# A change to a kernel

A Trainium2 kernel in raw Bass. Each change is traced through the code before it is run; then its result is given, and at the end why.

## The inputs

From the reference program:

~~~python
kernel_name = 'mk_seq_postln_d1_jaxref_r4_62a1d0'
~~~

The reference program's inputs, by name, type and shape:

~~~text
L0_attn_x: float32 [8, 512, 512]
L0_attn_in_proj_w: float32 [1536, 512]
L0_attn_in_proj_b: float32 [1536]
L0_attn_short_w: float32 [1536, 1, 3]
L0_attn_short_b: float32 [1536]
L0_attn_mlp_w0: float32 [64, 3]
L0_attn_mlp_b0: float32 [64]
L0_attn_sin_freq: float32 [1, 64]
L0_attn_mlp_w1: float32 [64, 64]
L0_attn_mlp_b1: float32 [64]
L0_attn_mlp_w2: float32 [64, 64]
L0_attn_mlp_b2: float32 [64]
L0_attn_mlp_w3: float32 [512, 64]
L0_attn_filter_bias: float32 [512]
L0_attn_out_proj_w: float32 [512, 512]
L0_attn_out_proj_b: float32 [512]
L0_ffn_wq_gate: int32 [1408, 512]
L0_ffn_s_gate: float32 [1408]
L0_ffn_wq_up: int32 [1408, 512]
L0_ffn_s_up: float32 [1408]
L0_ffn_wq_down: int32 [512, 1408]
L0_ffn_s_down: float32 [512]
~~~

## The kernel

This version passes the check below. Parts that the changes do not touch are left out, as marked.

~~~python
from contextlib import ExitStack
import concourse.bass as bass
from concourse import mybir
P = 128
NSEQ, L, D = 8, 512, 512
HID = 1408
TB = L // P
CB = D // P
HB = HID // P
TAPS = 3
ORDER = 64
HALVES = 2 * NSEQ
W = 2 * P
EPS = 1e-5
ZERO_POINT = 128.0
EXPONENT = 0x7F800000
LEAST_SCALE = 2.0 ** -40
HID_SHIFT = 2.0 ** 18
LEAST_SUM = 2.0 ** -60
INTO_RANGE = 2.0 ** -14
STAGES = 12
GROUP_OF_FLOAT = {0: 0, 1: 0, 2: 1, 3: 1, 4: 2, 5: 2, 7: 3, 8: 3, 9: 4, 10: 4, 11: 5, 12: 5}
GROUPS = 6
V, X1, X0 = 0, 1, 2
COLS = {V: 2, X1: 1, X0: 0}
MAGIC = 12582912.0
TWO_PI = 6.283185307179586
TWO_PI_HI = 6.28125
PI_BELOW = 3.1415925
# ... lines 30 to 35 left out
ALU = mybir.AluOpType
ACT = mybir.ActivationFunctionType
NFLOAT, NCODE, CODE_SLOTS, TEMPS = 17, 35, 5, 4
def unit(n, beat):
    m, q = (n - 4, HB - 2 + beat) if beat < 2 else (n - 3, beat - 2)
    return (m, q) if 0 <= m < HALVES else None
def before(m, q):
    return (m, q - 1) if q else (m - 1, HB - 1)
PAIRS_OF_BEAT = [[(0, 0)], [(0, 1), (0, 2)], [(0, 3)], [(1, 1)], [(1, 2)], [(1, 3)], [(2, 2)], [(2, 3)], [(3, 3)], [], []]
PROJECTION_OF_BEAT = {1: (0, V), 2: (0, X1), 3: (1, V), 4: (1, X1), 5: (0, X0), 6: (1, X0)}
INVERSE_OF_BEAT = {2: 0, 5: 1, 8: 2}
SPECTRUM_OF_BEAT = {0: (0, 1), 3: (2,), 6: (3,)}
LAST = HALVES - 1
BY_DMA = range(1, HALVES - 3)
BY_SQUARES = range(2, NSEQ)
SQUARE = 32
def shared(n, beat):
    ips, out, steps = n < HALVES, 0 <= n - 2 < HALVES, []
    if beat == 0 and 0 <= n - 3 < HALVES and n - 3 not in BY_DMA:
        steps += [("x2t", n - 3, 0), ("x2t", n - 3, 1)]
    if beat in (6, 7) and out:
        steps += [("op", n - 2, beat - 6)]
    if beat in PROJECTION_OF_BEAT and ips:
        steps += [("ip", n, *PROJECTION_OF_BEAT[beat])]
    if beat in (7, 8) and ips and n not in (1, 2):
        steps += [("tv", n, beat - 7)]
    if beat == 6 and n in (1, 2):
        steps += [("tv", n, 0), ("tv", n, 1)]
    if beat == 1 and out:
        steps += [("iv", n - 2, 3)]
    if beat in INVERSE_OF_BEAT and 1 <= n <= HALVES:
        steps += [("iv", n - 1, INVERSE_OF_BEAT[beat])]
    if beat in (9, 10) and n % 2 == 1 and n + 1 < HALVES and (n + 1) // 2 not in BY_SQUARES:
        steps += [("xt", (n + 1) // 2, 2 * (beat - 9) + b) for b in range(2)]
    if n % 2 == 1 and n + 1 < HALVES and beat == (6 if (n + 1) // 2 in BY_SQUARES else 8):
        steps += [("xs", (n + 1) // 2)]
    return steps
READER = {"ip": "conv", "iv": "y", "op": "ln1", "tv": "vsplit", "xt": "xsplit", "x2t": "x2split", "xs": "xscale"}
def readers(products):
    steps = []
    for kind, *at in products:
        steps += [(READER[kind], *at)]
        if kind == "ip" and at[2] == X1:
            steps += [("v1", at[0], at[1])]
    return steps
def beat_steps(n, beat):
    convs, out, ffn = 1 <= n <= HALVES, 0 <= n - 2 < HALVES, 0 <= n - 3 < HALVES
    done = 0 <= n - 4 < HALVES
    u = unit(n, beat)
    steps = []
    if u:
        steps += [("gu", *u)]
    earlier = shared(n, beat - 1) if beat else shared(n - 1, HB - 1)
# ... lines 89 to 143 left out
    if beat in (7, 8) and out:
# ... lines 145 to 147 left out
    if beat in (9, 10):
        steps += readers([p for p in shared(n, beat) if p[0] == "xt"])
    following = (n + 1) // 2
    if n % 2 == 1 and following in BY_SQUARES:
        if beat in (2, 3, 4, 5):
            steps += [("xmax", following, beat - 2), ("xturn", following, beat - 2)]
        if beat in (7, 8, 9, 10):
            steps += [("xsplit", following, beat - 7)]
    if n == 1 and beat == 6:
        steps += [("xmax", 1, tb) for tb in range(TB)]
    if beat == 10 and n - 2 in BY_DMA:
        steps += [("x2part", n - 2, 0), ("x2part", n - 2, 1), ("x2dma", n - 2)]
    if n % 2 == 0 and n // 2 + 1 in BY_SQUARES:
        if n == 2 and beat == 10:
            steps += [("xload", 2, kb) for kb in range(CB)]
        elif n > 2 and beat in (1, 3, 5, 7):
            steps += [("xload", n // 2 + 1, beat // 2)]
    return steps
STAGE_OF_BEAT = {0: (2, 3), 1: (4, 5, 6), 2: (7, 8), 3: (9, 10), 4: (11, 12), 5: (13, 14), 6: (15, ), 7: (16, )}
SCALED_IN_BEAT = {0: (1, 2), 1: (3,), 2: (4,), 4: (5,)}
SPEC_OF_BEAT = {(0, 6): 0, (0, 7): 1, (0, 8): 2, (1, 0): 3}
def group_steps(g):
    return [("wmax", k) for k in GROUP_OF_FLOAT if GROUP_OF_FLOAT[k] == g] + [("ws", g), ("wscale", g), ("wtaps", g)]
def setup_steps(n, beat):
    steps = []
    if n == 0:
        for g in SCALED_IN_BEAT.get(beat, ()):
            steps += group_steps(g)
        steps += {1: [("sin", 0), ("net", 1), ("arg", 1)], 2: [("sin", 1), ("arg", 2)], 3: [("net", 2), ("sin", 2)],
                  4: [("kmm", d) for d in range(TB)]}.get(beat, [])
        steps += [("stage", k) for k in STAGE_OF_BEAT.get(beat, ())]
    if (n, beat) in SPEC_OF_BEAT:
        steps += [("spec", SPEC_OF_BEAT[n, beat], r) for r in range(2)]
    first, after = ((beat - 5, beat - 4), (6 + (3 * beat) // 2, 6 + (3 * beat + 3) // 2),
                    (22 + (3 * beat) // 2, 22 + (3 * beat + 3) // 2))[n] if n < 3 else (NCODE, NCODE)
    return steps + [("code", k) for k in range(max(first, 0), min(after, NCODE))]
FILLING = {
    ("sin", 0): [("ip", 0, 0, 0)],
    ("ip", 0, 1, 1): [("ip", 0, 0, 2)],
    ("spec", 2, 1): [("conv", 0, 0, 2)],
    ("acc", 0, 0, 0, 1): [("conv", 0, 1, 2), ("code", 6), ("spec", 3, 1)],
    ("mul", 0, 1, 2, 0): [("conv", 1, 0, 0)],
    ("acc", 0, 1, 2, 1): [("conv", 1, 0, 1), ("v1", 1, 0), ("mul", 0, 0, 3, 0), ("acc", 0, 0, 3, 0), ("mul", 0, 0, 3, 1),
        ("acc", 0, 0, 3, 1), ("conv", 1, 1, 0), ("mul", 0, 2, 2, 0), ("acc", 0, 2, 2, 0), ("mul", 0, 2, 2, 1),
        ("acc", 0, 2, 2, 1), ("y", 0, 0)],
    ("conv", 1, 1, 1): [("fw", 0, 2)],
    ("iv", 0, 1): [("code", 12), ("y", 0, 1), ("z", 0, 0)],
    ("acc", 0, 1, 3, 0): [("conv", 1, 0, 2)],
    ("acc", 0, 1, 3, 1): [("mul", 0, 2, 3, 0), ("mul", 0, 2, 3, 1), ("code", 15)],
    ("z", 0, 1): [("code", 16)],
# ... lines 198 to 231 left out
EMPTYING = {
# ... lines 233 to 247 left out
def moved(steps, follows):
    out, gone = [], {s for group in follows.values() for s in group}
    for s in steps:
        if s not in gone:
            out += [s, *follows.get(s, ())]
    assert len(out) == len(steps)
    return out
def program():
    steps = [(kind, 0, tb) for tb in range(TB) for kind in ("xt", "xmax")] + [("xs", 0), ("xscale", 0)]
    steps += [("wmax", 0), ("wmax", 1), ("ws", 0), ("wscale", 0), ("stage", 0), ("stage", 1)]
    steps += [("xsplit", 0, tb) for tb in range(TB)] + [("wtaps", 0), ("net", 0), ("arg", 0), ("bias", ), ("scales", )]
    for n in range(HALVES + 4):
        for beat in range(HB):
            now = beat_steps(n, beat)
            at = next((k for k, s in enumerate(now) if s[0] == "mul"), len(now)) if n in (1, 2) else len(now)
            steps += now[:at] + setup_steps(n, beat) + now[at:]
    return moved(steps, {**FILLING, **EMPTYING})
def count(steps, *kinds):
    return {s: k for k, s in enumerate(s for s in steps if s[0] in kinds)}
def build(nc, x, win, wout, wg, wu, wd, fwd, shifted, inv, decay, z_pos, w0, w1, w2, w3, net_cols, fbias,
          conv_w, conv_cols, gate_cols, up_cols, down_row, out_row, identity, out):
    ctx = ExitStack()
    with ctx:
        def sb(name, shape, dt):
            return ctx.enter_context(nc.sbuf_tensor(name, shape, dt))
        def sem(name):
            return ctx.enter_context(nc.semaphore(name))
        steps = program()
        use = count([s for s in steps if s != ("xs", 0)], "xt", "ip", "tv", "iv", "op", "x2t", "xs")
        convs = count(steps, "conv")
        made = count(steps, "mul", "ln2")
        temp = {s: k for k, s in enumerate(s for s in steps if s[0] == "ln2" or s[0] == "mul" and (s[2] or s[4]))}
# ... lines 280 to 289 left out
        taps = sb("taps", [P, 12, TAPS], F32)
# ... lines 291 to 294 left out
        net = sb("net", [P, 4], F32)
        more_stages = sb("more_stages", [P, STAGES - TB, D], F32)
        ones = sb("ones", [P, P], F32)
        x_stat, w_stat = sb("x_stat", [P, 2, TB + 1], F32), sb("w_stat", [P, GROUPS, 3], F32)
        x_inv, x_scale = (sb(f"x_{n}", [P, 2], F32) for n in ("inv", "scale"))
        w_inv, w_scale = (sb(f"w_{n}", [P, GROUPS], F32) for n in ("inv", "scale"))
        taps_w, taps_x = sb("taps_w", [P, 12, TAPS], F32), sb("taps_x", [P, 2, 12, TAPS], F32)
        minus_half = sb("minus_half", [P, 2], F32)
        xstage = sb("xstage", [P, TB, D], F32)
# ... lines 304 to 321 left out
        gate_up = [ctx.enter_context(nc.psum_tensor(f"gate_up{n}", [P, 2, W], F32)) for n in range(2)]
        down = [ctx.enter_context(nc.psum_tensor(f"down{n}", [P, D], F32)) for n in range(2)]
        spectrum = [ctx.enter_context(nc.psum_tensor(f"spectrum{n}", [P, 2, W], F32)) for n in range(2)]
        bank = [ctx.enter_context(nc.psum_tensor(f"bank{n}", [P, D], F32)) for n in range(2)]
# ... lines 326 to 328 left out
        ones_set, x_max, w_max = sem("ones_set"), sem("x_max"), sem("w_max")
        sums_done, sums_read, x_step, w_step = sem("sums_done"), sem("sums_read"), sem("x_step"), sem("w_step")
        x_scaled, w_scaled, taps_set, w_lo_done = sem("x_scaled"), sem("w_scaled"), sem("taps_set"), sem("w_lo_done")
# ... lines 332 to 336 left out
        stage_hi, stage_used, code_done = sem("stage_hi"), sem("stage_used"), sem("code_done")
        bias_step, half_set, table_set = sem("bias_step"), sem("half_set"), sem("table_set")
        net_mm, net_step, net_sin = sem("net_mm"), sem("net_step"), sem("net_sin")
        k_mm, k_done, filt_mm, filt_done = sem("k_mm"), sem("k_done"), sem("filt_mm"), sem("filt_done")
        bank_ready, spectrum_ready = sem("bank_ready"), sem("spectrum_ready")
        gate_up_ready, down_done = sem("gate_up_ready"), sem("down_done")
        bank_read, made_done = [sem(f"bank_read{n}") for n in range(4)], sem("made_done")
# ... lines 344 to 353 left out
        def f32(ap):
            return ap.bitcast(F32)
        def flat(ap):
            return ap.rearrange("p a b -> p (a b)")
        def rows(kb):
            return slice(kb * P, (kb + 1) * P)
        floats = []
# ... lines 361 to 368 left out
        for kb in range(CB):
            floats.append((wout[rows(kb), :], wout_hi[:, kb, :], wout_lo[:, kb, :]))
        def float_slot(k):
            cols = floats[k][0].shape[-1]
            slot = x2[:, k % STAGES, :] if k % STAGES < TB else more_stages[:, k % STAGES - TB, :]
            if len(floats[k][0].shape) == 3:
                return slot[:, :2 * cols].rearrange("p (a c) -> p a c", a=2)
            return slot[:, :cols]
# ... lines 377 to 394 left out
        arg = tmp[:, 0, 0, :].rearrange("p (a b) -> p a b", a=2)
        turns = tmp[:, 1, 0, :].rearrange("p (a b) -> p a b", a=2)
        def half_of(k):
            return slice(k * ORDER, (k + 1) * ORDER)
        filter_banks = [down[0][:, :], down[1][:, :], flat(spectrum[0][:, :, :]), flat(spectrum[1][:, :, :])]
        first_sums = filter_banks[3]
        wide_ring = [bank[0][:, :], bank[1][:, :], flat(gate_up[0][:, :, :]), flat(gate_up[1][:, :, :])]
        wide_uses = use["x2t", 0, 0]
        bank_index = [k % 4 if k < wide_uses else (k - wide_uses) % 2 for k in range(len(use))]
        def bank_of(k):
            return wide_ring[bank_index[k]]
        def last_use(index, k):
            return max((n for n in range(k) if bank_index[n] == index), default=None)
        def read_of(k):
            return bank_read[bank_index[k]], bank_index[:k + 1].count(bank_index[k])
        def row_tile(m, b):
            return (xstage if m >= HALVES - 2 else x2)[:, pair_block(m, b), :]
        def temp_of(step):
            return tmp[:, temp[step] % TEMPS, :, :]
        def z_of(n, i):
            if n % 2 == 0:
                return za_hi[:, :, rows(i)], za_lo[:, :, rows(i)]
            return zb_hi[:, i % 2, :, :], zb_lo[:, i % 2, :, :]
        def by_squares(s):
            return min(max(s - BY_SQUARES[0], 0), len(BY_SQUARES))
        def x_blocks(s):
            return TB * by_squares(s) + s - by_squares(s)
        def turned_block(kb):
            return xstage[:, kb - 1, :] if kb else turned[:, :]
        def by_dma(m):
            return min(max(m - BY_DMA[0], 0), len(BY_DMA))
        def pair_block(m, b):
            return 2 * (m % 2) + b
# ... lines 428 to 445 left out
            def load_float(k):
                if k >= STAGES:
                    sp.wait_ge(w_lo_done, k - STAGES + 1)
                sp.dma_start(float_slot(k), floats[k][0]).then_inc(staged[k % STAGES], 16)
            def load_code(k):
                src, cols, _ = codes[k]
                n = k % CODE_SLOTS
                if k == 3:
                    sp.wait_ge(net_mm, 3)
                elif k >= CODE_SLOTS:
                    sp.wait_ge(code_done, k - CODE_SLOTS + 1)
                sp.dma_start(code_slots[n][:, :cols].bitcast(I32), src).then_inc(code_in[n], 16)
# ... lines 458 to 530 left out
        def _(act):
            A = nc.scalar.activation
# ... lines 533 to 543 left out
            for kind, *at in steps:
                if kind == "stage":
                    k, = at
                    act.wait_ge(staged[k % STAGES], 16 * (k // STAGES) + 16)
                    if k in GROUP_OF_FLOAT:
                        g = GROUP_OF_FLOAT[k]
                        act.wait_ge(w_scaled, g + 1)
                        A(floats[k][1], float_slot(k), ACT.Copy, scale=w_scale[:, g:g + 1]).then_inc(stage_hi, 1)
                    else:
                        A(floats[k][1], float_slot(k), ACT.Copy).then_inc(stage_hi, 1)
                elif kind == "sin":
                    layer, = at
                    act.wait_ge(net_step, 6 * (layer + 1))
                    A(arg, arg, ACT.Sin).then_inc(net_sin, 1)
                elif kind == "spec":
                    d, r = at
                    act.wait_ge(filt_mm, 2 * d + r + 1)
                    A(filt[:, d, r, :], filter_banks[(2 * d + r) % 2], ACT.Copy).then_inc(filt_done, 1)
                elif kind == "code":
                    k, = at
# ... lines 564 to 587 left out
                elif kind == "conv":
# ... lines 589 to 592 left out
                    if t == V and n > 0:
                        act.wait_ge(bank_ready, use["tv", n - 1, 1] + 1)
                    elif t == X1:
                        act.wait_ge(v1_done, 2 * n + c)
# ... lines 597 to 599 left out
                        act.wait_ge(z_lo_done, TB * (n - 1))
                    if n == 0 and c == 0:
                        act.wait_ge(bias_step, 6)
                    act.wait_ge(taps_set, 3 * n + t + 1 if n < 2 else GROUPS + n // 2)
                    dst = (cv[:, c, :], cx1[:, :], cx0[:, 2 * (n % 2) + c, :])[t]
                    for a, b in ((0, 1), (1, 2), (2, L)):
                        last = A(dst[:, a:b], bank_of(k)[:, a:b], ACT.Identity, scale=taps_x[:, n // 2 % 2, q, 2:3],
                                 bias=conv_bias[:, min(a, 2), q:q + 1])
                    last.then_inc(tap2_done, 1)
                elif kind == "vsplit":
                    n, jp = at
                    k = use["tv", n, jp]
                    act.wait_ge(bank_ready, k + 1)
                    if n > 0:
                        act.wait_ge(spectrum_ready, TB * (n - 1) + 2 * jp + 2)
# ... lines 615 to 665 left out
        def _(pool):
            G = nc.gpsimd
            G.memset(minus_half[:, :], -0.5).then_inc(half_set, 1)
            G.memset(ones[:, :], 1.0).then_inc(ones_set, 1)
            G.memset(x_stat[:, :, :], LEAST_SUM).then_inc(ones_set, 1)
            G.memset(w_stat[:, :, :], LEAST_SUM).then_inc(ones_set, 1)
            for kind, *at in steps:
                if kind == "stage":
                    k, = at
                    _, hi, lo = floats[k]
                    if k not in GROUP_OF_FLOAT:
                        pool.wait_ge(stage_hi, k + 1)
                        G.tensor_tensor(lo, float_slot(k), f32(hi), ALU.subtract).then_inc(stage_used, 1)
                elif kind == "v1":
                    n, c = at
                    for which in (V, X1):
                        pool.wait_ge(*read_of(use["ip", n, c, which]))
                    G.tensor_tensor(cv[:, c, :], cv[:, c, :], cx1[:, :], ALU.mult).then_inc(v1_done, 1)
                elif kind == "acc":
                    n, j, i, part = at
                    first, second = ("mul", n, j, i, 0), ("mul", n, j, i, 1)
                    if part == 0 and j:
                        pool.wait_ge(made_done, made[first] + 1)
                        pool.wait_ge(temp_added, temp["mul", n, j - 1, i, 1] + 1)
                        G.tensor_tensor(acc[:, i, :, :], acc[:, i, :, :], temp_of(first), ALU.add).then_inc(temp_added, 1)
                    elif part:
                        pool.wait_ge(made_done, made[second] + 1)
                        if j:
                            pool.wait_ge(temp_added, temp[first] + 1)
                        t = temp_of(second)
                        G.tensor_tensor(acc[:, i, 0, :], acc[:, i, 0, :], t[:, 1, :], ALU.subtract)
                        G.tensor_tensor(acc[:, i, 1, :], acc[:, i, 1, :], t[:, 0, :], ALU.add).then_inc(temp_added, 1)
                elif kind == "z":
                    n, i = at
                    h = n % 2
                    hi, lo = z_of(n, i)
                    pool.wait_ge(z_hi_done, TB * n + i + 1)
                    G.tensor_tensor(lo, cx0[:, 2 * h:2 * h + 2, rows(i)], f32(hi), ALU.subtract).then_inc(z_lo_done, 1)
                elif kind == "resid":
                    m, b = at
                    tb = pair_block(m, b)
                    if m >= HALVES - 2:
                        pool.wait_ge(x_in[tb], 16 * x_blocks(NSEQ) + 16)
                    else:
                        pool.wait_ge(res_in[tb], 16 * (m // 2 + 1))
                    if m == 0:
                        pool.wait_ge(late_in, 32)
                    G.tensor_tensor(row_tile(m, b), row_tile(m, b), out_bias[:, :], ALU.add).then_inc(res_biased, 1)
                elif kind == "x2add" and at[0] < LAST:
                    m, b = at
                    pool.wait_ge(made_done, made["ln2", m, b] + 1)
                    G.tensor_tensor(row_tile(m, b), row_tile(m, b), flat(temp_of(("ln2", m, b))), ALU.add).then_inc(temp_added, 1)
                elif kind == "var":
                    w, m = at
                    pool.wait_ge(ln_var[w], m + 1)
                    pool.wait_ge(ln_done[w], 2 * m)
                    G.tensor_tensor(rstd[:, w, :], var_eps[:, w, :], minus_half[:, :], ALU.pow).then_inc(ln_rstd[w], 1)
        @block.vector
        def _(dve):
            Vv = nc.vector
            TT, STT, TS = Vv.tensor_tensor, Vv.scalar_tensor_tensor, Vv.tensor_scalar
            Vv.memset(flat(hid[:, :, :]), 0.0).then_inc(zeros_set, 1)
            def greatest(out_ap, src):
                return Vv.tensor_reduce(out_ap, src, axis=mybir.AxisListType.X, op=ALU.max, apply_absolute_value=True)
            for kind, *at in steps:
                if kind == "xmax":
# ... lines 732 to 734 left out
                    dve.wait_ge(x_in[tb], 16 * x_blocks(s + 1))
                    greatest(x_stat[:, s % 2, tb:tb + 1], xstage[:, tb, :]).then_inc(x_max, 1)
                elif kind == "wmax":
                    k, = at
                    g = GROUP_OF_FLOAT[k]
                    dve.wait_ge(staged[k % STAGES], 16 * (k // STAGES) + 16)
                    part = sum(GROUP_OF_FLOAT.get(n) == g for n in range(k))
                    greatest(w_stat[:, g, part:part + 1], flat(float_slot(k))).then_inc(w_max, 1)
                elif kind == "xscale":
                    s, = at
                    least, scale = x_inv[:, s % 2:s % 2 + 1], x_scale[:, s % 2:s % 2 + 1]
                    if s == 0:
                        dve.wait_ge(sums_done, 1)
                        Vv.tensor_reduce(least, first_sums[:, :TB + 1], axis=mybir.AxisListType.X, op=ALU.add)\
                            .then_inc(sums_read, 1)
                        dve.wait_ge(sums_read, 1)
                    else:
                        k = use["xs", s]
                        dve.wait_ge(bank_ready, k + 1)
                        Vv.tensor_reduce(least, bank_of(k)[:, :TB + 1], axis=mybir.AxisListType.X, op=ALU.add)\
                            .then_inc(bank_read[bank_index[k]], 1)
                        dve.wait_ge(*read_of(k))
                    TS(least.bitcast(I32), least.bitcast(I32), EXPONENT, None, ALU.bitwise_and).then_inc(x_step, 1)
                    dve.wait_ge(x_step, 2 * s + 1)
                    TS(least, least, INTO_RANGE, None, ALU.mult).then_inc(x_step, 1)
                    dve.wait_ge(x_step, 2 * s + 2)
                    Vv.reciprocal(scale, least).then_inc(x_scaled, 1)
                    if s:
                        TS(taps_x[:, s % 2, :, :], taps_w[:, :, :], least, None, ALU.mult).then_inc(taps_set, 1)
                elif kind == "wscale":
                    g, = at
                    least, scale = w_inv[:, g:g + 1], w_scale[:, g:g + 1]
                    dve.wait_ge(sums_done, g + 2)
                    Vv.tensor_reduce(least, first_sums[:, 8 * g + 8:8 * g + 11], axis=mybir.AxisListType.X, op=ALU.add)\
                        .then_inc(sums_read, 1)
                    dve.wait_ge(sums_read, g + 2)
                    TS(least.bitcast(I32), least.bitcast(I32), EXPONENT, None, ALU.bitwise_and).then_inc(w_step, 1)
                    dve.wait_ge(w_step, 3 * g + 1)
                    TS(least, least, INTO_RANGE, None, ALU.mult).then_inc(w_step, 1)
                    dve.wait_ge(w_step, 3 * g + 2)
                    Vv.reciprocal(scale, least).then_inc(w_scaled, 1)
                elif kind == "stage" and at[0] in GROUP_OF_FLOAT:
                    k, = at
                    g = GROUP_OF_FLOAT[k]
                    dve.wait_ge(stage_hi, k + 1)
                    STT(out=floats[k][2], in0=float_slot(k), scalar=w_scale[:, g:g + 1], in1=floats[k][1],
                        op0=ALU.mult, op1=ALU.subtract).then_inc(w_lo_done, 1)
                elif kind == "wtaps":
                    g, = at
                    q = COLS[g % 3] * CB + 2 * (g // 3)
                    if g == 0:
                        dve.wait_ge(taps_in, 32)
                    TS(taps_w[:, q:q + 2, :], taps[:, q:q + 2, :], w_inv[:, g:g + 1], None, ALU.mult).then_inc(w_step, 1)
                    dve.wait_ge(w_step, 3 * g + 3)
                    TS(taps_x[:, 0, q:q + 2, :], taps_w[:, q:q + 2, :], x_inv[:, 0:1], None, ALU.mult).then_inc(taps_set, 1)
                elif kind == "bias":
                    dve.wait_ge(taps_in, 32)
                    done = 0
                    for row, tap, base in ((0, 2, in_out_bias[:, 1, :]), (1, 1, conv_bias[:, 0, :]), (2, 0, conv_bias[:, 1, :])):
                        TT(conv_bias[:, row, :], in_out_bias[:, 0, :], taps[:, :, tap], ALU.mult).then_inc(bias_step, 1)
                        dve.wait_ge(bias_step, done + 1)
                        TT(conv_bias[:, row, :], conv_bias[:, row, :], base, ALU.add).then_inc(bias_step, 1)
                        dve.wait_ge(bias_step, done + 2)
                        done += 2
                elif kind == "scales":
# ... lines 800 to 966 left out
                elif kind == "hmul":
# ... lines 968 to 970 left out
                    STT(out=hid[:, k % 2, :], in0=gate_up[k % 2][:, 1, :], scalar=hid_scale[:, q:q + 1], in1=hid[:, k % 2, :],
                        op0=ALU.mult, op1=ALU.mult).then_inc(h_done, 1)
                elif kind == "hlo":
                    m, q = at
                    k = HB * m + q
                    dve.wait_ge(h_hi_done, k + 1)
                    TT(hid_lo[:, k % 2, :], hid[:, k % 2, :], hid_hi[:, k % 2, :], ALU.subtract).then_inc(h_lo_done, 1)
        @block.tensor
        def _(pe):
            mm = nc.tensor.matmul
            def three(out_ap, terms):
                last, n = None, len(terms)
                for k, (ah, al, bh, bl) in enumerate(terms):
                    mm(out_ap, ah, bh, start=k == 0, stop=False)
                    mm(out_ap, ah, bl, start=False, stop=False)
                    last = mm(out_ap, al, bh, start=False, stop=k == n - 1)
                return last
            def free_bank(k):
                last = last_use(bank_index[k], k)
                if last is not None:
                    pe.wait_ge(*read_of(last))
                return bank_of(k)
            for kind, *at in steps:
# ... lines 994 to 1005 left out
                elif kind == "kmm":
                    d, = at
                    if d == 0:
                        pe.wait_ge(net_sin, 3)
                        pe.wait_ge(w3_in, 32)
                    if d == TB - 1:
                        pe.wait_ge(sums_read, GROUPS + 1)
                    mm(filter_banks[d], arg[half_of(d // 2), d % 2, :], out_bias[half_of(d // 2), :], start=True, stop=True).then_inc(k_mm, 1)
                elif kind == "spec":
                    d, r = at
                    if d == 0:
                        pe.wait_ge(k_done, TB + 1)
                        pe.wait_ge(decay_in, 16 * (TB + 3))
                    if 2 * d + r >= 2:
# ... lines 1020 to 1025 left out
                elif kind == "ip":
                    n, c, t = at
                    k = use["ip", n, c, t]
                    dst = free_bank(k)
                    if n < 2:
                        pe.wait_ge(w_lo_done, 2 * (3 * n + t) + 2)
                    if n % 2 == 0 and (c, t) == (0, V):
                        if n // 2 in BY_SQUARES:
                            pe.wait_ge(x_lo_done, TB * by_squares(n // 2) + TB)
                        else:
                            pe.wait_ge(*read_of(use["xt", n // 2, TB - 1]))
                    at0 = COLS[t] * D + (2 * (n % 2) + c) * P
                    cs = slice(at0, at0 + P)
                    three(dst[:, :], [(win_hi[:, kb, cs], win_lo[:, kb, cs], xT_hi[:, kb, :], xT_lo[:, kb, :])
                                      for kb in range(CB)]).then_inc(bank_ready, 1)
                elif kind == "xt":
                    s, tb = at
                    k = use["xt", s, tb]
# ... lines 1044 to 1047 left out
                    for c in range(CB):
                        last = nc.tensor.transpose(dst[:, rows(c)], xstage[:, tb, rows(c)], ident[:, :])
                    last.then_inc(bank_ready, 1)
                elif kind == "xs":
                    s, = at
                    dst, done = (first_sums, sums_done) if s == 0 else (free_bank(use["xs", s]), bank_ready)
                    pe.wait_ge(x_max, TB * (s + 1))
                    mm(dst[:, :TB + 1], ones[:, :], x_stat[:, s % 2, :], start=True, stop=True).then_inc(done, 1)
                elif kind == "ws":
                    g, = at
                    pe.wait_ge(w_max, 2 * g + 2)
                    mm(first_sums[:, 8 * g + 8:8 * g + 11], ones[:, :], w_stat[:, g, :], start=True, stop=True)\
                        .then_inc(sums_done, 1)
                elif kind == "tv":
                    n, jp = at
                    k = use["tv", n, jp]
                    dst = free_bank(k)
                    pe.wait_ge(v1_done, 2 * n + 2)
                    for j in range(2):
                        for c in range(2):
                            last = nc.tensor.transpose(dst[:, (2 * j + c) * P:(2 * j + c + 1) * P], cv[:, c, rows(2 * jp + j)],
                                                       ident[:, :])
                    last.then_inc(bank_ready, 1)
                elif kind == "fw":
                    n, j = at
                    k = TB * n + j
                    pe.wait_ge(*read_of(use["tv", n, j // 2]))
                    if k >= 2:
                        pe.wait_ge(made_done, made["mul", n - (j < 2), (j + 2) % 4, 3, 1] + 1)
                    else:
                        pe.wait_ge(k_done, TB + 1)
                        pe.wait_ge(stage_used, 1)
                    for r in range(2):
                        last = three(spectrum[k % 2][:, r, :], [(fwd_hi[:, rows(r)], fwd_lo[:, rows(r)], vT_hi[:, j, :],
                                                                 vT_lo[:, j, :])])
                    last.then_inc(spectrum_ready, 1)
# ... lines 1084 to 1154 left out
    cos, sin = np.cos(angle), np.sin(angle)
# ... lines 1156 to 1158 left out
    inv = np.concatenate([cos.T / P, -sin.T / P], axis=1)
# ... lines 1160 to 1169 left out
    def columns(v, n):
        return v.reshape(n, P).T
# ... lines 1172 to 1184 left out
ORDER_OF_ARGUMENTS = ["x", "win", "wout", "wg", "wu", "wd", "fwd", "shifted", "inv", "decay", "z_pos", "w0", "w1", "w2",
                      "w3", "net_cols", "fbias", "conv_w", "conv_cols", "gate_cols", "up_cols", "down_row", "out_row",
                      "identity"]
def kernel(**inputs):
    import concourse.bacc as _bacc
    from concourse import mybir as _mybir
    from concourse.bass_utils import run_bass_kernel_spmd as _run
    arrays = {**shape_constants(), **layouts(inputs)}
    nc = _bacc.Bacc("TRN2", target_bir_lowering=False, num_devices=1, dynamic_dma_scratch_size=1024)
    args = [nc.dram_tensor(f"in_{n}", arrays[n].shape, _mybir.dt.from_np(arrays[n].dtype), kind="ExternalInput").ap()
            for n in ORDER_OF_ARGUMENTS]
    out = nc.dram_tensor("out", (NSEQ * L, D), _mybir.dt.float32, kind="ExternalOutput").ap()
    build(nc, *args, out)
    r = _run(nc, [{f"in_{n}": arrays[n] for n in ORDER_OF_ARGUMENTS}], core_ids=[0])
    return r.results[0]["out"].reshape(NSEQ, L, D)
~~~

## The check

Each version is built for the chip and then run in the instruction-level simulator with its race detector on. The run must end, and the outputs must be finite and agree with the reference within bounds. A version can fail by a data race, a semaphore race, a deadlock, NaN or inf, wrong values, a read of memory that it has not written, or a refusal by the build. The simulator fills memory that was never written with NaN and refuses most reads of bytes that still belong to an earlier tile.

## Change 1, to the kernel above

~~~diff
--- before.py
+++ after.py
@@ -21,6 +21,7 @@
 STAGES = 12
 GROUP_OF_FLOAT = {0: 0, 1: 0, 2: 1, 3: 1, 4: 2, 5: 2, 7: 3, 8: 3, 9: 4, 10: 4, 11: 5, 12: 5}
 GROUPS = 6
+SETS = ((0,), (1, 2), (3, 4, 5))
 V, X1, X0 = 0, 1, 2
 COLS = {V: 2, X1: 1, X0: 0}
 MAGIC = 12582912.0
@@ -63,12 +64,12 @@
         steps += [("tv", n, 0), ("tv", n, 1)]
     if beat == 1 and out:
         steps += [("iv", n - 2, 3)]
+    if beat == 5 and n % 2 == 1 and n + 1 < HALVES:
+        steps += [("xs", (n + 1) // 2)]
     if beat in INVERSE_OF_BEAT and 1 <= n <= HALVES:
         steps += [("iv", n - 1, INVERSE_OF_BEAT[beat])]
     if beat in (9, 10) and n % 2 == 1 and n + 1 < HALVES and (n + 1) // 2 not in BY_SQUARES:
         steps += [("xt", (n + 1) // 2, 2 * (beat - 9) + b) for b in range(2)]
-    if n % 2 == 1 and n + 1 < HALVES and beat == (6 if (n + 1) // 2 in BY_SQUARES else 8):
-        steps += [("xs", (n + 1) // 2)]
     return steps
 READER = {"ip": "conv", "iv": "y", "op": "ln1", "tv": "vsplit", "xt": "xsplit", "x2t": "x2split", "xs": "xscale"}
 def readers(products):
@@ -150,11 +151,13 @@
     following = (n + 1) // 2
     if n % 2 == 1 and following in BY_SQUARES:
         if beat in (2, 3, 4, 5):
-            steps += [("xmax", following, beat - 2), ("xturn", following, beat - 2)]
+            steps += [("xturn", following, beat - 2)]
         if beat in (7, 8, 9, 10):
             steps += [("xsplit", following, beat - 7)]
-    if n == 1 and beat == 6:
-        steps += [("xmax", 1, tb) for tb in range(TB)]
+    if n == 3 and beat in (1, 2, 3, 4):
+        steps += [("xmax", 2, beat - 1)]
+    if n % 2 == 0 and n // 2 + 1 in BY_SQUARES and n > 2 and beat in (4, 6, 8, 10):
+        steps += [("xmax", n // 2 + 1, (beat - 4) // 2)]
     if beat == 10 and n - 2 in BY_DMA:
         steps += [("x2part", n - 2, 0), ("x2part", n - 2, 1), ("x2dma", n - 2)]
     if n % 2 == 0 and n // 2 + 1 in BY_SQUARES:
@@ -163,26 +166,29 @@
         elif n > 2 and beat in (1, 3, 5, 7):
             steps += [("xload", n // 2 + 1, beat // 2)]
     return steps
-STAGE_OF_BEAT = {0: (2, 3), 1: (4, 5, 6), 2: (7, 8), 3: (9, 10), 4: (11, 12), 5: (13, 14), 6: (15, ), 7: (16, )}
-SCALED_IN_BEAT = {0: (1, 2), 1: (3,), 2: (4,), 4: (5,)}
+STAGE_OF_BEAT = {2: (4, 5, 6), 6: (7, 8), 7: (9, 10, 11, 12), 8: (13, 14), 9: (15, 16)}
 SPEC_OF_BEAT = {(0, 6): 0, (0, 7): 1, (0, 8): 2, (1, 0): 3}
-def group_steps(g):
-    return [("wmax", k) for k in GROUP_OF_FLOAT if GROUP_OF_FLOAT[k] == g] + [("ws", g), ("wscale", g), ("wtaps", g)]
 def setup_steps(n, beat):
     steps = []
     if n == 0:
-        for g in SCALED_IN_BEAT.get(beat, ()):
-            steps += group_steps(g)
-        steps += {1: [("sin", 0), ("net", 1), ("arg", 1)], 2: [("sin", 1), ("arg", 2)], 3: [("net", 2), ("sin", 2)],
+        steps += {1: [("net", 1), ("arg", 1)], 2: [("sin", 1), ("arg", 2)], 3: [("net", 2), ("sin", 2)],
                   4: [("kmm", d) for d in range(TB)]}.get(beat, [])
+        if beat == 5:
+            steps += [("wmax", k) for k in range(7, 13)]
+        elif beat == 6:
+            steps += [("ws", 2), ("wscale", 2), ("wtaps", 2)]
         steps += [("stage", k) for k in STAGE_OF_BEAT.get(beat, ())]
+        if beat == 6:
+            steps += [("scales", )]
     if (n, beat) in SPEC_OF_BEAT:
         steps += [("spec", SPEC_OF_BEAT[n, beat], r) for r in range(2)]
     first, after = ((beat - 5, beat - 4), (6 + (3 * beat) // 2, 6 + (3 * beat + 3) // 2),
                     (22 + (3 * beat) // 2, 22 + (3 * beat + 3) // 2))[n] if n < 3 else (NCODE, NCODE)
     return steps + [("code", k) for k in range(max(first, 0), min(after, NCODE))]
 FILLING = {
-    ("sin", 0): [("ip", 0, 0, 0)],
+    ("wmax", 5): [("ip", 0, 0, 0)],
+    ("wscale", 1): [("ip", 0, 1, 0)],
+    ("vsplit", 0, 0): [("xmax", 1, tb) for tb in range(TB)],
     ("ip", 0, 1, 1): [("ip", 0, 0, 2)],
     ("spec", 2, 1): [("conv", 0, 0, 2)],
     ("acc", 0, 0, 0, 1): [("conv", 0, 1, 2), ("code", 6), ("spec", 3, 1)],
@@ -191,7 +197,7 @@
         ("acc", 0, 0, 3, 1), ("conv", 1, 1, 0), ("mul", 0, 2, 2, 0), ("acc", 0, 2, 2, 0), ("mul", 0, 2, 2, 1),
         ("acc", 0, 2, 2, 1), ("y", 0, 0)],
     ("conv", 1, 1, 1): [("fw", 0, 2)],
-    ("iv", 0, 1): [("code", 12), ("y", 0, 1), ("z", 0, 0)],
+    ("iv", 0, 1): [("code", 12), ("xscale", 1), ("y", 0, 1), ("z", 0, 0)],
     ("acc", 0, 1, 3, 0): [("conv", 1, 0, 2)],
     ("acc", 0, 1, 3, 1): [("mul", 0, 2, 3, 0), ("mul", 0, 2, 3, 1), ("code", 15)],
     ("z", 0, 1): [("code", 16)],
@@ -254,8 +260,11 @@
     return out
 def program():
     steps = [(kind, 0, tb) for tb in range(TB) for kind in ("xt", "xmax")] + [("xs", 0), ("xscale", 0)]
-    steps += [("wmax", 0), ("wmax", 1), ("ws", 0), ("wscale", 0), ("stage", 0), ("stage", 1)]
-    steps += [("xsplit", 0, tb) for tb in range(TB)] + [("wtaps", 0), ("net", 0), ("arg", 0), ("bias", ), ("scales", )]
+    steps += [("wmax", 0), ("wmax", 1), ("ws", 0), ("net", 0), ("xsplit", 0, 0), ("xsplit", 0, 1), ("wscale", 0)]
+    steps += [("xsplit", 0, 2), ("xsplit", 0, 3), ("stage", 0), ("stage", 1), ("bias", )]
+    steps += [("wmax", k) for k in range(2, 6)] + [("ws", 1), ("arg", 0), ("sin", 0), ("wtaps", 0), ("wscale", 1)]
+    steps += [("stage", 2), ("stage", 3), ("wtaps", 1)]
+    steps += [("xmax", 1, tb) for tb in range(TB)]
     for n in range(HALVES + 4):
         for beat in range(HB):
             now = beat_steps(n, beat)
@@ -273,7 +282,7 @@
         def sem(name):
             return ctx.enter_context(nc.semaphore(name))
         steps = program()
-        use = count([s for s in steps if s != ("xs", 0)], "xt", "ip", "tv", "iv", "op", "x2t", "xs")
+        use = count(steps, "xt", "ip", "tv", "iv", "op", "x2t")
         convs = count(steps, "conv")
         made = count(steps, "mul", "ln2")
         temp = {s: k for k, s in enumerate(s for s in steps if s[0] == "ln2" or s[0] == "mul" and (s[2] or s[4]))}
@@ -295,9 +304,9 @@
         net = sb("net", [P, 4], F32)
         more_stages = sb("more_stages", [P, STAGES - TB, D], F32)
         ones = sb("ones", [P, P], F32)
-        x_stat, w_stat = sb("x_stat", [P, 2, TB + 1], F32), sb("w_stat", [P, GROUPS, 3], F32)
+        x_stat, w_stat = sb("x_stat", [P, 2, TB + 1], F32), sb("w_stat", [P, 3, 2, 3], F32)
         x_inv, x_scale = (sb(f"x_{n}", [P, 2], F32) for n in ("inv", "scale"))
-        w_inv, w_scale = (sb(f"w_{n}", [P, GROUPS], F32) for n in ("inv", "scale"))
+        w_inv, w_scale = (sb(f"w_{n}", [P, 3, 2], F32) for n in ("inv", "scale"))
         taps_w, taps_x = sb("taps_w", [P, 12, TAPS], F32), sb("taps_x", [P, 2, 12, TAPS], F32)
         minus_half = sb("minus_half", [P, 2], F32)
         xstage = sb("xstage", [P, TB, D], F32)
@@ -398,6 +407,19 @@
             return slice(k * ORDER, (k + 1) * ORDER)
         filter_banks = [down[0][:, :], down[1][:, :], flat(spectrum[0][:, :, :]), flat(spectrum[1][:, :, :])]
         first_sums = filter_banks[3]
+        def of_group(g, per_group):
+            return per_group[:, COLS[g % 3], g // 3:g // 3 + 1]
+        def of_set(which, per_group):
+            kinds, h = ((slice(2, 3), 0), (slice(0, 2), 0), (slice(0, 3), 1))[which]
+            return per_group[:, kinds, h:h + 1]
+        def by_kind(all_taps):
+            return all_taps.rearrange("p (t h c) k -> p t h (c k)", t=3, h=2)
+        def sums_of_set(which):
+            return first_sums[:, 16 * which + 16:16 * which + 16 + 3 * len(SETS[which])].rearrange("p (a b) -> p a b", b=3)
+        def row_sums(s):
+            return first_sums[:, :TB + 1] if s == 0 else bank_of(use["iv", 2 * s - 2, 1])[:, W:W + TB + 1]
+        def sums_before(s):
+            return len(SETS) + s if s else 0
         wide_ring = [bank[0][:, :], bank[1][:, :], flat(gate_up[0][:, :, :]), flat(gate_up[1][:, :, :])]
         wide_uses = use["x2t", 0, 0]
         bank_index = [k % 4 if k < wide_uses else (k - wide_uses) % 2 for k in range(len(use))]
@@ -547,8 +569,8 @@
                     act.wait_ge(staged[k % STAGES], 16 * (k // STAGES) + 16)
                     if k in GROUP_OF_FLOAT:
                         g = GROUP_OF_FLOAT[k]
-                        act.wait_ge(w_scaled, g + 1)
-                        A(floats[k][1], float_slot(k), ACT.Copy, scale=w_scale[:, g:g + 1]).then_inc(stage_hi, 1)
+                        act.wait_ge(w_scaled, 1 + sum(g >= first[0] for first in SETS[1:]))
+                        A(floats[k][1], float_slot(k), ACT.Copy, scale=of_group(g, w_scale)).then_inc(stage_hi, 1)
                     else:
                         A(floats[k][1], float_slot(k), ACT.Copy).then_inc(stage_hi, 1)
                 elif kind == "sin":
@@ -600,7 +622,7 @@
                         act.wait_ge(z_lo_done, TB * (n - 1))
                     if n == 0 and c == 0:
                         act.wait_ge(bias_step, 6)
-                    act.wait_ge(taps_set, 3 * n + t + 1 if n < 2 else GROUPS + n // 2)
+                    act.wait_ge(taps_set, 1 if n == 0 and t == V else 2 if n == 0 else 3 if n == 1 else len(SETS) + n // 2)
                     dst = (cv[:, c, :], cx1[:, :], cx0[:, 2 * (n % 2) + c, :])[t]
                     for a, b in ((0, 1), (1, 2), (2, L)):
                         last = A(dst[:, a:b], bank_of(k)[:, a:b], ACT.Identity, scale=taps_x[:, n // 2 % 2, q, 2:3],
@@ -739,21 +761,13 @@
                     g = GROUP_OF_FLOAT[k]
                     dve.wait_ge(staged[k % STAGES], 16 * (k // STAGES) + 16)
                     part = sum(GROUP_OF_FLOAT.get(n) == g for n in range(k))
-                    greatest(w_stat[:, g, part:part + 1], flat(float_slot(k))).then_inc(w_max, 1)
+                    greatest(w_stat[:, COLS[g % 3], g // 3, part:part + 1], flat(float_slot(k))).then_inc(w_max, 1)
                 elif kind == "xscale":
                     s, = at
                     least, scale = x_inv[:, s % 2:s % 2 + 1], x_scale[:, s % 2:s % 2 + 1]
-                    if s == 0:
-                        dve.wait_ge(sums_done, 1)
-                        Vv.tensor_reduce(least, first_sums[:, :TB + 1], axis=mybir.AxisListType.X, op=ALU.add)\
-                            .then_inc(sums_read, 1)
-                        dve.wait_ge(sums_read, 1)
-                    else:
-                        k = use["xs", s]
-                        dve.wait_ge(bank_ready, k + 1)
-                        Vv.tensor_reduce(least, bank_of(k)[:, :TB + 1], axis=mybir.AxisListType.X, op=ALU.add)\
-                            .then_inc(bank_read[bank_index[k]], 1)
-                        dve.wait_ge(*read_of(k))
+                    dve.wait_ge(sums_done, sums_before(s) + 1)
+                    Vv.tensor_reduce(least, row_sums(s), axis=mybir.AxisListType.X, op=ALU.add).then_inc(sums_read, 1)
+                    dve.wait_ge(sums_read, sums_before(s) + 1)
                     TS(least.bitcast(I32), least.bitcast(I32), EXPONENT, None, ALU.bitwise_and).then_inc(x_step, 1)
                     dve.wait_ge(x_step, 2 * s + 1)
                     TS(least, least, INTO_RANGE, None, ALU.mult).then_inc(x_step, 1)
@@ -762,31 +776,31 @@
                     if s:
                         TS(taps_x[:, s % 2, :, :], taps_w[:, :, :], least, None, ALU.mult).then_inc(taps_set, 1)
                 elif kind == "wscale":
-                    g, = at
-                    least, scale = w_inv[:, g:g + 1], w_scale[:, g:g + 1]
-                    dve.wait_ge(sums_done, g + 2)
-                    Vv.tensor_reduce(least, first_sums[:, 8 * g + 8:8 * g + 11], axis=mybir.AxisListType.X, op=ALU.add)\
-                        .then_inc(sums_read, 1)
-                    dve.wait_ge(sums_read, g + 2)
+                    which, = at
+                    least, scale = of_set(which, w_inv), of_set(which, w_scale)
+                    dve.wait_ge(sums_done, which + 2)
+                    Vv.tensor_reduce(least, sums_of_set(which), axis=mybir.AxisListType.X, op=ALU.add).then_inc(sums_read, 1)
+                    dve.wait_ge(sums_read, which + 2)
                     TS(least.bitcast(I32), least.bitcast(I32), EXPONENT, None, ALU.bitwise_and).then_inc(w_step, 1)
-                    dve.wait_ge(w_step, 3 * g + 1)
+                    dve.wait_ge(w_step, 3 * which + 1)
                     TS(least, least, INTO_RANGE, None, ALU.mult).then_inc(w_step, 1)
-                    dve.wait_ge(w_step, 3 * g + 2)
+                    dve.wait_ge(w_step, 3 * which + 2)
                     Vv.reciprocal(scale, least).then_inc(w_scaled, 1)
                 elif kind == "stage" and at[0] in GROUP_OF_FLOAT:
                     k, = at
                     g = GROUP_OF_FLOAT[k]
                     dve.wait_ge(stage_hi, k + 1)
-                    STT(out=floats[k][2], in0=float_slot(k), scalar=w_scale[:, g:g + 1], in1=floats[k][1],
+                    STT(out=floats[k][2], in0=float_slot(k), scalar=of_group(g, w_scale), in1=floats[k][1],
                         op0=ALU.mult, op1=ALU.subtract).then_inc(w_lo_done, 1)
                 elif kind == "wtaps":
-                    g, = at
-                    q = COLS[g % 3] * CB + 2 * (g // 3)
-                    if g == 0:
+                    which, = at
+                    if which == 0:
                         dve.wait_ge(taps_in, 32)
-                    TS(taps_w[:, q:q + 2, :], taps[:, q:q + 2, :], w_inv[:, g:g + 1], None, ALU.mult).then_inc(w_step, 1)
-                    dve.wait_ge(w_step, 3 * g + 3)
-                    TS(taps_x[:, 0, q:q + 2, :], taps_w[:, q:q + 2, :], x_inv[:, 0:1], None, ALU.mult).then_inc(taps_set, 1)
+                    plain, scaled, first = (of_set(which, by_kind(t)) for t in (taps[:, :, :], taps_w[:, :, :], taps_x[:, 0, :, :]))
+                    count_of = len(SETS[which])
+                    TT(scaled, plain, of_set(which, w_inv).to_broadcast([P, count_of, 2 * TAPS]), ALU.mult).then_inc(w_step, 1)
+                    dve.wait_ge(w_step, 3 * which + 3)
+                    TS(first, scaled, x_inv[:, 0:1], None, ALU.mult).then_inc(taps_set, 1)
                 elif kind == "bias":
                     dve.wait_ge(taps_in, 32)
                     done = 0
@@ -978,9 +992,11 @@
         @block.tensor
         def _(pe):
             mm = nc.tensor.matmul
-            def three(out_ap, terms):
+            def three(out_ap, terms, halfway=None):
                 last, n = None, len(terms)
                 for k, (ah, al, bh, bl) in enumerate(terms):
+                    if halfway and 2 * k == n:
+                        pe.wait_ge(*halfway)
                     mm(out_ap, ah, bh, start=k == 0, stop=False)
                     mm(out_ap, ah, bl, start=False, stop=False)
                     last = mm(out_ap, al, bh, start=False, stop=k == n - 1)
@@ -1009,7 +1025,7 @@
                         pe.wait_ge(net_sin, 3)
                         pe.wait_ge(w3_in, 32)
                     if d == TB - 1:
-                        pe.wait_ge(sums_read, GROUPS + 1)
+                        pe.wait_ge(sums_read, 3)
                     mm(filter_banks[d], arg[half_of(d // 2), d % 2, :], out_bias[half_of(d // 2), :], start=True, stop=True).then_inc(k_mm, 1)
                 elif kind == "spec":
                     d, r = at
@@ -1028,7 +1044,7 @@
                     k = use["ip", n, c, t]
                     dst = free_bank(k)
                     if n < 2:
-                        pe.wait_ge(w_lo_done, 2 * (3 * n + t) + 2)
+                        pe.wait_ge(w_lo_done, 2 * (3 * n + t) + 1)
                     if n % 2 == 0 and (c, t) == (0, V):
                         if n // 2 in BY_SQUARES:
                             pe.wait_ge(x_lo_done, TB * by_squares(n // 2) + TB)
@@ -1037,7 +1053,8 @@
                     at0 = COLS[t] * D + (2 * (n % 2) + c) * P
                     cs = slice(at0, at0 + P)
                     three(dst[:, :], [(win_hi[:, kb, cs], win_lo[:, kb, cs], xT_hi[:, kb, :], xT_lo[:, kb, :])
-                                      for kb in range(CB)]).then_inc(bank_ready, 1)
+                                      for kb in range(CB)], (w_lo_done, 2 * (3 * n + t) + 2) if n < 2 else None)\
+                        .then_inc(bank_ready, 1)
                 elif kind == "xt":
                     s, tb = at
                     k = use["xt", s, tb]
@@ -1050,14 +1067,16 @@
                     last.then_inc(bank_ready, 1)
                 elif kind == "xs":
                     s, = at
-                    dst, done = (first_sums, sums_done) if s == 0 else (free_bank(use["xs", s]), bank_ready)
+                    if s:
+                        free_bank(use["iv", 2 * s - 2, 1])
                     pe.wait_ge(x_max, TB * (s + 1))
-                    mm(dst[:, :TB + 1], ones[:, :], x_stat[:, s % 2, :], start=True, stop=True).then_inc(done, 1)
+                    mm(row_sums(s), ones[:, :], x_stat[:, s % 2, :], start=True, stop=True).then_inc(sums_done, 1)
                 elif kind == "ws":
-                    g, = at
-                    pe.wait_ge(w_max, 2 * g + 2)
-                    mm(first_sums[:, 8 * g + 8:8 * g + 11], ones[:, :], w_stat[:, g, :], start=True, stop=True)\
-                        .then_inc(sums_done, 1)
+                    which, = at
+                    pe.wait_ge(w_max, (2, 6, 12)[which])
+                    if which == 2:
+                        pe.wait_ge(k_done, TB)
+                    mm(sums_of_set(which), ones[:, :], of_set(which, w_stat), start=True, stop=True).then_inc(sums_done, 1)
                 elif kind == "tv":
                     n, jp = at
                     k = use["tv", n, jp]
@@ -1077,6 +1096,7 @@
                     else:
                         pe.wait_ge(k_done, TB + 1)
                         pe.wait_ge(stage_used, 1)
+                        pe.wait_ge(sums_read, 1 + len(SETS))
                     for r in range(2):
                         last = three(spectrum[k % 2][:, r, :], [(fwd_hi[:, rows(r)], fwd_lo[:, rows(r)], vT_hi[:, j, :],
                                                                  vT_lo[:, j, :])])
~~~

### Trace

1. Hunks in order.
- `SETS` is added: three sets of weight groups.
- `shared`: `xs` goes to beat 5 of odd n, before `iv`.
- `beat_steps`: `xmax` moves away from `xturn`.
- `setup_steps`, `FILLING`, `program`: setup is reordered; `xmax 1` and `xscale 1` move.
- `use`: `xs` leaves the bank ring.
- `w_stat` becomes [P,3,2,3]; `w_inv` and `w_scale` become [P,3,2].
- New helpers address sets. `row_sums(s)` takes columns 256..260 of the bank of `iv 2s-2, 1`.
- ACT: scale operand, `w_scaled` and `taps_set` waits.
- DVE: `wmax`, `wscale`, `stage` and `wtaps` use the layout of the sets; `xscale` reads `row_sums(s)` and waits by `sums_before(s)`.
- PE: `three` gains `halfway`; waits of `kmm`, `ip`, `xs`, `ws`, `fw` change.

2. Do the sets name the right groups? `COLS[g % 3], g // 3` gives g0 → (2,0), g1 → (1,0), g2 → (0,0), g3..5 → half 1. Set 0 is `slice(2,3)`, h 0; set 1 is `slice(0,2)`, h 0; set 2 is all, h 1. The old tap index was `COLS*4 + 2*(g//3)`, and `by_kind` splits 12 as t=3, h=2, c=2, which is the same index. Each group writes parts 0 and 1; part 2 keeps the Pool memset of `LEAST_SUM`. Sum columns are 16..18, 32..37 and 48..56, disjoint from 0..4. They match.

3. Are the new operands legal? `of_group` gives [P,1], a per-partition scalar. In `wtaps`, `scaled` and `plain` are [P,n,1,6], and the broadcast is [P,n,6]. The element counts agree, and the middle dimension is 1. `c` has step 3 and `k` step 1, so `(c k)` merges to 6. Matmul moving is [P,n,1,3] against output [P,n,3], again equal counts. Whether the builder wants equal ranks is not shown, so a small doubt stays. Each reduce reads one PSUM tensor, which is legal.

4. Semaphore values of the sums. PE order: `xs 0`, `ws 0`, `ws 1`, `ws 2` (n=0 beat 6), `xs 1` (n=1 beat 5). `sums_done` is 1,2,3,4,5. DVE waits 1, then 2,3,4, then `sums_before(1)+1` = 5; for s=7 it waits 11. PE reaches 11 at `xs 7`. `w_step` runs 1,2,3 for set 0, 4,5,6 for set 1, 7,8,9 for set 2, because `wtaps 0` precedes `wscale 1`. They agree.

5. `w_max`: `ws` waits 2, 6, 12. `wmax 0,1`, then 2..5, then 7..12 give 2, 6, 12. `wmax 12` waits 32 on `staged[0]`; load 12 waits `w_lo_done` 1, given by `stage 0`, earlier on DVE. No cycle. In the same way load 16 waits 5, given by `stage 5`'s predecessor `stage 4` in beat 2.

6. `ip`: halfway through CB=4, k=2 waits for the second float's low half. For `ip 0,0,V` this is 1 then 2, and kb 0,1 come from the first float. The floats behind sit in the lines left out, but the pairing agrees with two floats per group. `ip 0,0,0` follows `wmax 5`; DVE does stages 0 and 1 before that, so PE does not hold back `ws 1` for ever. `ip 0,1,0` follows `wscale 1` and needs nothing newer.

7. `taps_set`: set 0 makes 1, set 1 makes 2, set 2 makes 3, `xscale 1` makes 4. `conv` waits 1 for V, 2 for the rest of n=0, 3 for n=1, and 3+1=4 for n=2. For n=14 it waits 10 = 3+7. Closed. `xscale 2` at n=3 writes parity 0, whose users n=0,1 lie behind.

8. First-sums bank (spectrum 1). Does `ws 1` write while DVE reads set 0? DVE reads in `wscale 0`, then does `wmax 2..5`, on which `ws 1` waits. `wscale 1` precedes `wmax 7`, so `ws 2` is ordered too. `kmm 3` waits `sums_read` 3, after `wscale 1`. `ws 2` waits `k_done` TB; the increments are in lines left out. `fw 0,0` and `fw 0,1` wait `sums_read` 4. Each DVE read of this bank is ordered against PE writes.

9. `xmax`: for s=1 it is listed once in `program` and moved by `FILLING` after `vsplit 0,0`, before `xs 1`. For s=2 it runs at n=3 beats 1..4, with `xs 2` at beat 5 and `xturn` at beats 2..5. For s=3 it runs at n=4 beats 4,6,8,10 after loads at 1,3,5,7. `xs s` waits 4(s+1), and counts are in order of s. Closed.

10. The row sums' bank. For s=1, PE does
`free_bank(use["iv", 2 * s - 2, 1])`, then `mm(row_sums(s), ...).then_inc(sums_done, 1)`.
The next shared product is `("iv", 0, 1)`, as `shared` puts `xs` directly before it at beat 5. Both use the bank of `use["iv",0,1]`: `xs` at columns 256..260, `iv` presumably at the first W=256. Bytes are apart, and `xs` is complete as an accumulation before `iv` starts; a first matmul clears bits, not data. So the values survive.

11. Is the DVE read ordered against the `iv` writes? DVE does
`dve.wait_ge(sums_done, sums_before(s) + 1)` and then reduces `row_sums(s)` from PSUM. It increments `sums_read`. The only PE waits on `sums_read` are `kmm` (3) and `fw` (4, k<2); `iv` gained none in the diff. The `iv` code is left out, but no changed line there waits for value 5. `xscale 1` is listed after `("iv", 0, 1)`, so the DVE steps that feed `iv` come earlier and do not imply the read. When the products of this `iv` are ready, PE starts its matmuls, and DVE is free to reduce from the same bank on the same partitions.

12. Would disjoint columns save it? The Trainium skill, on PSUM, states that a TensorE write and a VectorE read in one bank and quadrant collide even at disjoint columns, with an error and wrong reader data, and that guarding has to be by bank. The removed lines gave `xs` its own ring use, with `bank_read` incremented by the reduce, so the next PE writer waited for that read. That guard has gone. The same pattern recurs for s=2..7: `xs` and `iv` stand together in beat 5 and `xscale` comes as reader in beat 6.

13. Weighing. Addresses, counts and waits of the set scheme close. The fault is the unordered DVE read of `row_sums(1)` beside PE's `iv 0,1` in one PSUM bank, at n=1 beat 5, the first of seven. It depends on the checker acting at bank rather than byte granularity, and left-out `iv` waits are a remaining doubt. Operand ranks in `wtaps` and `ws` are a lesser risk. The forecast is a PSUM bank conflict.

Verdict before the run: it fails with a data race (chance of passing: 42 in 100).

### Result

The version failed with a data race.

~~~text
PsumBankConflict: PSUM bank conflict (core 0): DVE READ(gate_up0) and the earlier PE WRITE(gate_up0) both use PSUM bank 0, partitions 0-31, and nothing orders them: the earlier instruction is PE instruction #209 and engine DVE is only synchronized with PE instructions through #205.
Prior Instruction I-7911 :  PE Matmult out=[dt.float32@gate_up0_set+128:[[512, 128], [1, 128]]] in=[dt.float32@inv_sb_set+128:[[256, 128], [1, 128]], dt.float32@acc_set+896:[[2048, 128], [1, 128]]] start_tensor_calc=False stop_tensor_calc=True tile_size=(128, 128) tile_position=(0, 0)  update:S[bank_ready]++1
Current Instruction I-4516 : DVE TensorReduce wait:S[sums_done]>=5 out=[dt.float32@x_inv_set+1:[[2, 128], [1, 1]]] in=[dt.float32@gate_up0_set+256:[[512, 128], [1, 5]]] op=AluOpType.add axis=AxisListType.X  update:S[sums_read]++1
~~~

## Trying a fix

Step 11 found it: DVE I-4516, waiting only for `sums_done` 5, reads columns 256 to 260 of `gate_up0`; PE #209 (I-7911) is a matmul of `iv 0,1` there, beyond #205. `xscale`, listed after that `iv`, must also await its `bank_ready`.

~~~diff
--- before.py
+++ after.py
@@ -767,4 +767,6 @@
                     least, scale = x_inv[:, s % 2:s % 2 + 1], x_scale[:, s % 2:s % 2 + 1]
                     dve.wait_ge(sums_done, sums_before(s) + 1)
+                    if s:
+                        dve.wait_ge(bank_ready, use["iv", 2 * s - 2, 1] + 1)
                     Vv.tensor_reduce(least, row_sums(s), axis=mybir.AxisListType.X, op=ALU.add).then_inc(sums_read, 1)
                     dve.wait_ge(sums_read, sums_before(s) + 1)
~~~

The reduce now follows the last matmul of the `iv` beside it, for `s` 1 to 7. `y` comes right after `xscale` and likely runs on DVE, so its `bank_read` also covers the reduce before the next writer. A deadlock is unlikely, because each `iv` precedes its `xscale` in `steps`. The doubts are left-out moves in `FILLING` and a later fault that this one hid. Chance of passing: 82 in 100.

The patched version passed the check.

The run confirms that the added wait removes the conflict and that the check ends clean; it was not run on a chip. The patch cures the fault, giving up the overlap of the reduce with the `iv` matmuls. A PE wait on `sums_read` before `iv` is another place. "There" is loose: I-7911 writes from column 128, 128 wide. For `s` above 1, "each `iv` precedes its `xscale`" rests on left-out lines. For every `s`, so does the claim that `y` on DVE covers the reduce before the next writer of the bank, though the pass agrees with it.

## Why change 1 failed

The rule that decides comes from the Trainium skill's PSUM page: TensorE and VectorE accesses to one bank and quadrant must be ordered, whatever the columns. Before the change `xs` had its own ring use: its reduce raised `bank_read`, and the next PE user of the bank waited for it in `free_bank`.

A chip would be harmed if the two accesses overlap: the page measures `PSUM_COLLISION` and wrong reader data, even at disjoint columns.

The trace in hindsight. Step 11 decided it, and step 12 supplied the bank rule. Step 10's "presumably at the first W=256" and step 11's account of `iv` rested on left-out lines; the message bears out the lack of order and shows one `iv` matmul inside those columns. Step 13's doubt about bank granularity is settled: disjoint columns were refused. The doubts about operand ranks in `wtaps` and `ws` are settled for the build, since the patched version keeps those lines and passed. Step 8's `k_done` increments stay unprinted, but that version passed with them too.

To carry over. When a small result is moved out of a PSUM bank ring into spare columns of another product's bank, check that its reader on another engine is ordered against that product's matmuls by bank and quadrant, not by column, and that the wait lost with its ring use has a replacement.
